# A small Pool instruction added to the per-tile gather routine, with a scratch cell for it, in a three-layer relational graph network kernel

A Trainium2 kernel in raw Bass, reviewed for correctness before it was run.

## The reference

~~~python
import numpy as np
import jax
import jax.numpy as jnp
def _softmax(x, axis=-1):
    return jax.nn.softmax(x, axis=axis)
def _gelu(x):
    return jax.nn.gelu(x, approximate=True)
def _silu(x):
    return jax.nn.silu(x)
def _sigmoid(x):
    return jax.nn.sigmoid(x)
def _layernorm(x, axis=-1, eps=1e-05):
    m = jnp.mean(x, axis=axis, keepdims=True)
    v = jnp.var(x, axis=axis, keepdims=True)
    return (x - m) / jnp.sqrt(v + eps)
def _scatter_add(tgt, idx, src, axis=0):
    return tgt.at[idx].add(src)
def _segment_sum(src, seg, n):
    return jax.ops.segment_sum(src, seg, n)
kernel_name = 'mk_gnn_resnorm_d1_gnn_r16_c835c6'
def setup_inputs(seed: int=0):
    np.random.seed(seed)
    _w = jnp.asarray
    def _rec_inputs():
        import jax
        import jax.numpy as jnp
        _gk = jax.random.key(seed)
        x = -0.0006008 + 1.001 * jax.random.normal(jax.random.fold_in(_gk, 1), (6250, 256), jnp.float32)
        src = jax.random.randint(jax.random.fold_in(_gk, 2), (100000,), 0, 6250, jnp.int32)
        dst = jnp.minimum((6250 * jax.random.uniform(jax.random.fold_in(_gk, 3), (100000,)) ** 2.0).astype(jnp.int32), 99999)
        _o = jnp.argsort(dst, stable=True)
        src = src[_o]
        dst = dst[_o]
        edge_attr_32 = 0.000398968 + 1.00027 * jax.random.normal(jax.random.fold_in(_gk, 11), (100000, 32), jnp.float32)
        edge_type_3 = jax.random.randint(jax.random.fold_in(_gk, 13), (100000,), 0, 3, jnp.int32)
        return (x, src, dst, edge_attr_32, edge_type_3)
    x, src, dst, edge_attr_32, edge_type_3 = _rec_inputs()
    def _L0_gnn_setup():
        import jax, jax.numpy as jnp
        import numpy as np
        N_NODES = 625
        N_EDGES = 10000
        D = 256
        NUM_REL = 3
        NUM_DISTS = 32
        N_LAYERS = 3
        def _gcn_forward(x, edge_index, edge_type, edge_attr, weights, roots, biases, edge_w, edge_b):
            n = x.shape[0]
            src, dst = (edge_index[0], edge_index[1])
            ew = edge_attr @ edge_w + edge_b
            rel_masks = [(edge_type == i).astype(x.dtype) for i in range(NUM_REL)]
            inv_cnt = [1.0 / jnp.maximum(jax.ops.segment_sum(m, dst, num_segments=n), 1.0) for m in rel_masks]
            for l in range(N_LAYERS):
                residual = x
                msg = jax.nn.relu(x[src] * ew)
                out = jnp.zeros((n, D), dtype=x.dtype)
                for i in range(NUM_REL):
                    h = jax.ops.segment_sum(msg * rel_masks[i][:, None], dst, num_segments=n)
                    h = h * inv_cnt[i][:, None]
                    out = out + h @ weights[l, i]
                out = out + x @ roots[l] + biases[l]
                x = residual + jax.nn.relu(out)
            return x
        key = jax.random.key(seed)
        ks = jax.random.split(key, 12)
        s = 1.0 / np.sqrt(D)
        inp = {'x': jax.random.normal(ks[0], (N_NODES, D), dtype=jnp.float32), 'edge_index': jax.random.randint(ks[1], (2, N_EDGES), 0, N_NODES, dtype=jnp.int32), 'edge_type': jax.random.randint(ks[2], (N_EDGES,), 0, NUM_REL, dtype=jnp.int32), 'edge_attr': jax.random.normal(ks[3], (N_EDGES, NUM_DISTS), dtype=jnp.float32), 'weights': jax.random.normal(ks[4], (N_LAYERS, NUM_REL, D, D), dtype=jnp.float32) * s, 'roots': jax.random.normal(ks[5], (N_LAYERS, D, D), dtype=jnp.float32) * s, 'biases': jax.random.normal(ks[6], (N_LAYERS, D), dtype=jnp.float32) * 0.01, 'edge_w': jax.random.normal(ks[7], (NUM_DISTS, D), dtype=jnp.float32) * (1.0 / np.sqrt(NUM_DISTS)), 'edge_b': jax.random.normal(ks[8], (D,), dtype=jnp.float32) * 0.01}
        return inp
    _L0_gnn_all = _L0_gnn_setup()
    _L0_gnn_in = {k: v for k, v in _L0_gnn_all.items() if k in ('weights', 'roots', 'biases', 'edge_w', 'edge_b')}
    del _L0_gnn_all
    return {'x': x, 'src': src, 'dst': dst, 'edge_attr_32': edge_attr_32, 'edge_type_3': edge_type_3, 'L0_gnn_weights': _L0_gnn_in['weights'], 'L0_gnn_roots': _L0_gnn_in['roots'], 'L0_gnn_biases': _L0_gnn_in['biases'], 'L0_gnn_edge_w': _L0_gnn_in['edge_w'], 'L0_gnn_edge_b': _L0_gnn_in['edge_b']}
def reference(x, src, dst, edge_attr_32, edge_type_3, L0_gnn_weights, L0_gnn_roots, L0_gnn_biases, L0_gnn_edge_w, L0_gnn_edge_b):
    import jax
    import jax.numpy as jnp
    def _L0_gnn_ref(x, edge_index, edge_type, edge_attr, weights, roots, biases, edge_w, edge_b):
        import jax, jax.numpy as jnp
        import numpy as np
        N_NODES = 625
        N_EDGES = 10000
        D = 256
        NUM_REL = 3
        NUM_DISTS = 32
        N_LAYERS = 3
        def _gcn_forward(x, edge_index, edge_type, edge_attr, weights, roots, biases, edge_w, edge_b):
            n = x.shape[0]
            src, dst = (edge_index[0], edge_index[1])
            ew = edge_attr @ edge_w + edge_b
            rel_masks = [(edge_type == i).astype(x.dtype) for i in range(NUM_REL)]
            inv_cnt = [1.0 / jnp.maximum(jax.ops.segment_sum(m, dst, num_segments=n), 1.0) for m in rel_masks]
            for l in range(N_LAYERS):
                residual = x
                msg = jax.nn.relu(x[src] * ew)
                out = jnp.zeros((n, D), dtype=x.dtype)
                for i in range(NUM_REL):
                    h = jax.ops.segment_sum(msg * rel_masks[i][:, None], dst, num_segments=n)
                    h = h * inv_cnt[i][:, None]
                    out = out + h @ weights[l, i]
                out = out + x @ roots[l] + biases[l]
                x = residual + jax.nn.relu(out)
            return x
        return _gcn_forward(x, edge_index, edge_type, edge_attr, weights, roots, biases, edge_w, edge_b)
    edge_index = jnp.stack([src, dst])
    x = _layernorm(x + _L0_gnn_ref(x, edge_index, edge_type_3, edge_attr_32, L0_gnn_weights, L0_gnn_roots, L0_gnn_biases, L0_gnn_edge_w, L0_gnn_edge_b), axis=-1)
    return x
_drawn_inputs = setup_inputs
def setup_inputs(seed=0):
    import zlib
    import numpy as np
    out = dict(_drawn_inputs(seed))
    spreads = {}
    factors = {'L0_gnn_biases': 8.0, 'L0_gnn_edge_b': 8.0}
    for name, (base, spread) in spreads.items():
        noise = np.random.default_rng([zlib.crc32(name.encode()), seed]).standard_normal(out[name].shape)
        drawn = base * np.exp(spread * noise) if base else spread * noise
        out[name] = jnp.asarray(drawn.astype(out[name].dtype))
    for name, factor in factors.items():
        out[name] = (out[name] * factor).astype(out[name].dtype)
    return out
~~~

## The kernel before

This version passed the check below.

Parts that the change does not touch are left out, as marked.

~~~python
import concourse.bass as bass
from concourse import mybir
from contextlib import ExitStack
def plan():
    rest = [g for g in range(194) if not 13 <= g < 22]
    order = [rest[i // 2] if i % 2 == 0 else rest[-1 - i // 2] for i in range(len(rest))]
    order += list(range(13, 22)) + [194, 195]
    place = [4 * order.index(j // 4) + j % 4 for j in range(782)]
    def tile(node, way):
        u = min(1.0, max(0.0, node / 6250.0)) ** 0.5
        return min(782.0, max(0.0, 781.25 * u + way * 6 * (100000 * u * (1 - u)) ** 0.5 / 128))
    spans = [(int(tile(128 * k - 32, -1)) if k else 0, min(782, int(tile(128 * (k + 1), 1)) + 1)) for k in range(49)]
    ready = sorted((max(place[a:b]) // 2 + 3, k) for k, (a, b) in enumerate(spans))
    starts, last = [], -4
    for i, (q, k) in enumerate(ready):
        q = max(q, last + (6 if last < 380 else 4 if q < 390 else 2))
        q += q % 2 if q < 390 else 0
        starts.append(q)
        last = q
    first = []
    for g in range(196):
        near = [k for k in range(49) if tile(128 * (k + 1), 1) >= 4 * g]
        first.append(min(near[0] if near else 48, 45))
    return order, place, spans, [k for _, k in ready], starts, first
def block_limits():
    import numpy as np
    _, place, spans, blocks, starts, first = plan()
    limits = np.zeros((2, 7 * 128), np.float32)
    limits[1] = 1e9
    for j in range(782):
        limits[0, j] = 128 * first[j // 4]
        if first[j // 4] + 4 < 49:
            limits[1, j] = 128 * (first[j // 4] + 4) - 32
    for k, q in zip(blocks, starts):
        for j in range(782):
            if place[j] >= 2 * (q - 2):
                if j < spans[k][0]:
                    limits[1, j] = min(limits[1, j], 128 * k - 32)
                else:
                    limits[0, j] = max(limits[0, j], 128 * (k + 1))
    return np.ascontiguousarray(limits.reshape(2, 7, 128).transpose(2, 0, 1))
def gnn_program(nc, x_in, src, dst, edge_attr, edge_type, weights, roots, biases, edge_w, edge_b, due, out):
    F32, F32R, BF16, I32 = mybir.dt.float32, mybir.dt.float32r, mybir.dt.bfloat16, mybir.dt.int32
    ALU = mybir.AluOpType
    ACT = mybir.ActivationFunctionType
    AX = mybir.AxisListType
    DVE = mybir.EngineType.DVE
    N, E, D, R, L = 6250, 100000, 256, 3, 3
    NT = 782
    LAST = E - 128 * (NT - 1)
    NP = NT // 2
    CH = 7
    CL = NT - 128 * (CH - 1)
    WN = 32
    WK = WN * R
    ACC = N * R + WK
    NB = 49
    NLAST = N - 128 * (NB - 1)
    NG = NQ = 196
    XR, SR, TR, AR = 12, 8, 3, 6
    XB, XT, TB = 4, 2, 4
    PAD = 1000000
    BR = 448
    HW = 12
    HIGH = -4096
    x1 = nc.dram_tensor("x1", (N, D), F32).ap()
    x2 = nc.dram_tensor("x2", (N, D), F32).ap()
    attr_t = nc.dram_tensor("attr_t", (NG, 64, 512), F32).ap()
    HR = 128 * R * NB
    sums = nc.dram_tensor("sums", (HR + 128, D), F32).ap()
    xs = [x_in, x1, x2, out]
    order, _, _, blocks, starts, first = plan()
    def rows(k):
        return 128 if blocks[k] < NB - 1 else NLAST
    def tiles_of(g):
        return 4 if g < NG - 1 else NT - 4 * (NG - 1)
    def ring(l, i, depth, per):
        n = l * per + i
        return n % depth, n // depth + 1
    ctx = ExitStack()
    with ctx:
        def sb(name, shape, dt=F32):
            return ctx.enter_context(nc.sbuf_tensor(name, shape, dt))
        def sem(name):
            return ctx.enter_context(nc.semaphore(name))
        def sems(name, n):
            return [sem(f"{name}{i}") for i in range(n)]
        acc = sb("acc", [128, 2, ACC])
        accf = acc[:, :, :].rearrange("p h k -> p (h k)")
        idx = sb("idx", [128, NT], I32)
        kr = sb("kr", [128, NT], BF16)
        lo = sb("lo", [128, NT])
        hb = sb("hb", [128, NT], BF16)
        xg = sb("xg", [128, XR, D])
        S = sb("S", [128, SR, WK])
        at = sb("at", [128, TR, 512], F32R)
        hs = sb("hs", [128, 3, 4, 64])
        W = sb("W", [128, 8, D])
        bias = sb("bias", [128, D])
        wsb = sb("wsb", [128, 2, D], F32R)
        iota = sb("iota", [128, 148], BF16)
        ident = sb("ident", [128, 128])
        oh_a = sb("oh_a", [128, AR, 128], BF16)
        oh_b = sb("oh_b", [128, SR, HW], BF16)
        inv = sb("inv", [128, 147])
        cnt = sb("cnt", [128, 148])
        diff = sb("diff", [128, 128])
        brow = sb("brow", [33, BR], I32)
        base = sb("base", [128, CH])
        duet = sb("duet", [128, 2, CH])
        bad = sb("bad", [128, 2])
        flag = sb("flag", [1, 1], I32)
        mask = sb("mask", [128, 1], I32)
        zcol = sb("zcol", [128, 1])
        ones = sb("ones", [128, 1])
        eps = sb("eps", [128, 1])
        xblk = sb("xblk", [128, XB, D])
        xT = sb("xT", [128, XT, D])
        t = sb("t", [128, TB, D])
        x0b = lo[:, 0:2 * D].rearrange("p (i d) -> p i d", i=2)
        bst = sb("bst", [128, 2, 6])
        mv = sb("mv", [128, 2, 2])
        sd = sb("sd", [128, 2, 1])
        rs = sb("rs", [128, 2, 1])
        nm = duet[:, 0, 0:2].unsqueeze(2)
        P0 = 2 * ACC - 5 * 896 - D
        prep = [accf[:, P0 + 896 * i:P0 + 896 * (i + 1)] for i in range(5)]
        p_src = prep[0].bitcast(I32)
        p_f, p_rel, p_off, p_in = prep[1:5]
        Wf = W[:, :, :].rearrange("p m d -> p (m d)")
        p_dst, p_typ, p_hb = Wf[:, 0:896].bitcast(I32), Wf[:, 896:1792].bitcast(I32), Wf[:, 896:1792]
        p_lo = t[:, :, :].rearrange("p i d -> p (i d)")[:, 0:896]
        p_high = p_src[:, 0:D].bitcast(F32)
        Z = [0, 7200, 25200, 27700, 30300, P0, 2 * ACC]
        p_ew = accf[:, P0 + 5 * 896:P0 + 5 * 896 + D]
        def c3(p):
            return p.rearrange("q (c p) -> q c p", p=128)
        bank = [ctx.enter_context(nc.psum_tensor(f"bank{i}", [128, 512], F32)) for i in range(8)]
        pE = bank[0:2]
        pA = bank[2:4]
        pT = bank[4]
        pH = bank[5]
        pD = bank[6:8]
        s_pad, s_cst, s_id, s_zc, s_one, s_ez = (sem(n) for n in (
            "s_pad", "s_cst", "s_id", "s_zc", "s_one", "s_ez"))
        s_src, s_dst, s_typ, s_ew, s_due = (sem(n) for n in ("s_src", "s_dst", "s_typ", "s_eww", "s_due"))
        s_pf, s_pt, s_pc, s_idx, s_pca, s_wsb = (sem(n) for n in ("s_pf", "s_pt", "s_pc", "s_idx", "s_pca", "s_wsb"))
        s_ch = sem("s_ch")
        s_z0 = sem("s_z0")
        s_flag = sem("s_flag")
        s_g = sems("s_g", XR)
        s_e, s_m, s_r, s_S, s_sc, s_acc = (sem(n) for n in ("s_e", "s_m", "s_r", "s_S", "s_sc", "s_acc"))
        s_an = sems("s_an", 3)
        s_hi, s_lo, s_tr, s_atc = sem("s_hi"), sem("s_lo"), sem("s_tr"), sem("s_atc")
        s_ao = sems("s_ao", TR)
        s_at = sems("s_at", TR)
        s_oh, s_ob, s_cn, s_cm, s_inv, s_df = (sem(n) for n in (
            "s_oh", "s_ob", "s_cn", "s_cm", "s_inv", "s_df"))
        s_w = sem("s_w")
        s_xl = sems("s_xl", XB)
        s_x0 = sems("s_x0", 2)
        s_xt, s_xc, s_d0, s_d1, s_f0, s_f1, s_nm, s_z = (sem(n) for n in (
            "s_xt", "s_xc", "s_d0", "s_d1", "s_f0", "s_f1", "s_nm", "s_z"))
        s_rd, s_ax = sem("s_rd"), sem("s_ax")
        s_dc = sems("s_dc", TB)
        s_st, s_sq, s_no = sem("s_st"), sem("s_sq"), sem("s_no")
        s_xo = sems("s_xo", TB)
        producers = {"load": ("sync", 16), "swdge0": ("gpsimd", 16), "swdge1": ("gpsimd", 16),
                     "swdge2": ("gpsimd", 16), "pool": ("gpsimd", 1), "act": ("scalar", 1),
                     "pe": ("tensor", 1), "dve": ("vector", 1)}
        s_gen = {p: sem(f"s_gen_{p}") for p in producers}
        s_turn = {p: sem(f"s_turn_{p}") for p in ("sync", "gpsimd", "scalar", "tensor", "vector")}
        block = ctx.enter_context(nc.Block())
        def uses(l, i, depth, per):
            return len(range(i, l * per, depth))
        def tile(n):
            return 4 * order[n // 4] + n % 4
        def starting(q, lag):
            return [k for k in range(NB) if starts[k] + lag == q]
        def wide(l, k):
            return l == 0 and k < NB - 4 and starts[k + 1] - starts[k] >= 6
        def turn_step(k):
            return starts[k] - (2 if k < NB - 2 else 4)
        def mix_step(l, k, m):
            if k == NB - 2:
                return starts[k] + (-1, 0, 1, 1)[m]
            if m == 0 and k == NB - 1:
                return turn_step(k) + 2
            return starts[k] + (2 * m if wide(l, k) else 1 + m)
        def products(k, m):
            b = pD[m // 2] if k < NB - 1 else pE[m // 2]
            return b[0:rows(k), 256 * (m % 2):256 * (m % 2) + 256]
        def acc_by(k):
            return min(NT, 2 * (starts[k] - 2))
        def slot(l, j):
            return 4 * ((l * NQ + j // 4) % (SR // 4)) + j % 4
        end = starts[-1] + 16
        G_x, G_sum = xg[:, 0, :], xg[:, 3, :]
        G_w, G_at = xg[0:33, 1, :], xg[0:33, 2, 0:128]
        G_eq, G_eqb, G_tri = xg[:, 4, 0:128], xg[:, 4, 128:256], xg[:, 5, 0:128]
        G_h = xg[:, 6:9, :]
        G_key, G_lo, G_hb, G_bef, G_ok, G_row, G_dump = (xg[:, 9, c:c + 1] for c in range(7))
        G_inv = xg[:, 9, 8:11]
        G_src, G_dst, G_node, G_hi, G_typ = (xg[:, 9, c:c + 1].bitcast(I32) for c in range(12, 17))
        G_one = xg[:, 5, 128:256].bitcast(BF16)[:, 0:147]
        G_an = hs[:, 0, 0, 0:32]
        G_T = t[:, 0:4, :].rearrange("p a (b c) -> p (a b) c", c=128)
        G_t, G_x0, G_xb = xT[:, 0, :], xT[:, 1, :], xblk[:, 0, :]
        G_pk, G_pc = bank[0][:, 256:384], pH[:, 0:147]
        def start_steps():
            return [
                ("load", lambda e, i: e.dma_start(G_w[0:32, :], edge_w)),
                ("load", lambda e, i: e.dma_start(G_w[32:33, :], edge_b.rearrange("(a n) -> a n", a=1))),
                ("dve", lambda e, i: e.memset(G_at[32:33, :], 1.0)),
                ("dve", lambda e, i: e.memset(G_an, 0.0)),
                ("dve", lambda e, i: e.memset(inv[:, :], 0.0)),
                ("pool", lambda e, i: e.memset(G_tri, 1.0)),
                ("pool", lambda e, i: e.affine_select(out=G_tri, in_=G_tri, compare_op=ALU.is_gt, fill=0.0, base=0,
                                                      pattern=[[-1, 128]], channel_multiplier=1)),
                ("pool", lambda e, i: e.iota(G_dump, [[0, 1]], base=HR, channel_multiplier=1,
                                             allow_small_or_imprecise_dtypes=True)),
            ]
        def layer_steps(l):
            half = (HR + 128) // 2
            zero = [("load", lambda e, i, h=h: e.dma_start(
                sums[half * h:half * (h + 1), :].rearrange("(p r) d -> p (r d)", p=128),
                accf[:, 0:half * D // 128])) for h in range(2)]
            return zero + [("load", lambda e, i, r=r: e.dma_start(
                W[:, 2 * r:2 * r + 2, :],
                (weights[l, r] if r < R else roots[l]).rearrange("(h p) o -> p h o", p=128))) for r in range(R + 1)] + [
                ("load", lambda e, i: e.dma_start(bias[:, :], biases[l:l + 1, :].broadcast_to([128, D])))]
        def col(a, i):
            return a[:, i:i + 1] if isinstance(i, int) else a[:, bass.ds(i, 1)]
        def edge_steps(l, n):
            steps = [
                ("load", lambda e, i: e.dma_start(G_an[0:n, :], edge_attr[bass.ds(i * 128, n), :])),
                ("pe", lambda e, i: e.transpose(pT[0:32, 0:128], G_an, ident[:, :])),
                ("act", lambda e, i: e.activation(G_at[0:32, :], pT[0:32, 0:128], ACT.Copy)),
                ("pe", lambda e, i: e.matmul(pE[0][:, 0:256], G_at, G_w, start=True, stop=True)),
                ("dve", lambda e, i: e.tensor_copy(G_src, col(idx, i))),
                ("dve", lambda e, i: e.tensor_copy(G_lo, col(lo, i))),
                ("load", lambda e, i: e.dma_start(G_node[0:n, :], dst[bass.ds(i * 128, n)]
                                                  .rearrange("(p a) -> p a", a=1))),
                ("load", lambda e, i: e.dma_start(G_typ[0:n, :], edge_type[bass.ds(i * 128, n)]
                                                  .rearrange("(p a) -> p a", a=1))),
                ("dve", lambda e, i: e.tensor_scalar(G_hi, G_node, 7, None, ALU.logical_shift_right)),
                ("dve", lambda e, i: e.scalar_tensor_tensor(G_hb, G_hi, 3.0, G_typ, ALU.mult, ALU.add)),
                (f"swdge{l}", lambda e, i: e.indirect_dma_start(
                    out=G_x, out_offset=None, in_=xs[l],
                    in_offset=bass.IndirectOffsetOnAxis(ap=G_src, axis=0))),
                ("dve", lambda e, i: e.tensor_tensor(G_x, G_x, pE[0][:, 0:256], ALU.mult)),
                ("act", lambda e, i: e.activation(G_x, G_x, ACT.Relu)),
                ("dve", lambda e, i: e.scalar_tensor_tensor(G_key, G_hb, 128.0, G_lo, ALU.mult, ALU.subtract)),
                ("dve", lambda e, i: e.tensor_scalar(G_key, G_key, 0.5, None, ALU.add)),
                ("pe", lambda e, i: e.matmul(G_pk, G_key.to_broadcast([128, 128]), ident[:, :],
                                             start=True, stop=True)),
                ("dve", lambda e, i: e.tensor_scalar(G_eq, G_pk, G_key, None, ALU.is_equal)),
                ("dve", lambda e, i: e.tensor_tensor(G_eqb, G_eq, G_tri, ALU.mult)),
                ("dve", lambda e, i: e.tensor_reduce(G_bef, G_eqb, AX.X, ALU.add)),
                ("dve", lambda e, i: e.tensor_scalar(G_ok, G_key, float(HR), None, ALU.is_lt)),
# ... lines 261 to 366 left out
                    eng.wait_ge(s_an[g], 16)
            phase(start_steps())
            for l in range(L):
                phase(layer_steps(l))
                phase(edge_steps(l, 128))
                phase(edge_steps(l, 128), 1, NT - 2)
                phase([("dve", lambda e, i: e.memset(G_node, PAD))])
                phase(edge_steps(l, LAST), NT - 1)
                if l == 0:
                    phase(count_steps())
                phase(node_steps(l, 128), 0, NB - 1)
                phase(node_steps(l, NLAST), NB - 1)
            if name == "sync":
                eng.wait_ge(s_gen["load"], done["load"])
                for l in range(L):
                    eng.wait_ge(s_gen[f"swdge{l}"], done[f"swdge{l}"])
        def both(eng, name, fast):
            eng.wait_ge(s_flag, 4)
            late = eng.value_load(flag[0:1, 0:1], min_val=0, max_val=128 * 128 * CH + 128 * CH)
            with eng.If(late == 0):
                fast()
            with eng.Else():
                general(eng, name)
        @block.sync
        def _(eng):
            eng.wait_ge(s_pad, 3)
            for p, a, s in ((p_src, src, s_src), (p_dst, dst, s_dst), (p_typ, edge_type, s_typ)):
                eng.dma_start(c3(p)[:, 0:CH - 1, :],
                              a[0:128 * 128 * (CH - 1)].rearrange("(c q p) -> q c p", q=128, p=128)).then_inc(s, 16)
                eng.dma_start(c3(p)[0:CL - 1, CH - 1, :],
                              a[128 * 128 * (CH - 1):128 * (NT - 1)].rearrange("(q p) -> q p", p=128)).then_inc(s, 16)
                eng.dma_start(c3(p)[CL - 1:CL, CH - 1, 0:LAST],
                              a[128 * (NT - 1):E].rearrange("(q p) -> q p", q=1)).then_inc(s, 16)
            eng.wait_ge(s_ez, 1)
            for i in range(2):
                eng.dma_start(p_ew[32 * i:32 * i + 32, :], edge_w).then_inc(s_ew, 16)
            eng.dma_start(p_ew[64:65, :], edge_b.rearrange("(a n) -> a n", a=1)).then_inc(s_ew, 16)
            eng.dma_start(duet[:, :, :], due).then_inc(s_due, 16)
            def load_weights(l):
                eng.wait_ge(s_pca, 4)
                if l:
                    eng.wait_ge(s_rd, NB * l)
                for i in range(R):
                    eng.dma_start(W[:, 2 * i:2 * i + 2, :],
                                  weights[l, i].rearrange("(h p) o -> p h o", p=128)).then_inc(s_w, 16)
                eng.dma_start(W[:, 6:8, :], roots[l].rearrange("(h p) o -> p h o", p=128)).then_inc(s_w, 16)
                eng.dma_start(bias[:, :], biases[l:l + 1, :].broadcast_to([128, D])).then_inc(s_w, 16)
            def load_attr(g):
                if g >= 3:
                    eng.wait_ge(s_tr, g - 2)
                if g < NG - 1:
                    eng.dma_start(hs[:, g % 3, :, 32:64], edge_attr[512 * order[g]:512 * (order[g] + 1), :]
                                  .rearrange("(j p) d -> p j d", p=128)).then_inc(s_an[g % 3], 16)
                else:
                    eng.dma_start(hs[:, g % 3, 0, 32:64], edge_attr[512 * g:512 * g + 128, :]).then_inc(s_an[g % 3], 16)
                    eng.dma_start(hs[0:LAST, g % 3, 1, 32:64], edge_attr[128 * (NT - 1):E, :]).then_inc(s_an[g % 3], 16)
            def keep_attr(g):
                w = 128 * tiles_of(g)
                eng.wait_ge(s_atc, g + 1)
                eng.dma_start(attr_t[g, :, 0:w], at[0:64, g % TR, 0:w].bitcast(F32)).then_inc(s_ao[g % TR], 16)
            def reload_attr(l, g):
                G = l * NG + g
                eng.wait_ge(s_e, l * NP + 2 * max(0, g - TR + 1))
                w = 128 * tiles_of(g)
                eng.dma_start(at[0:64, G % TR, 0:w].bitcast(F32), attr_t[g, :, 0:w]).then_inc(s_at[G % TR], 16)
            def load_x(l, k):
                K, n = NB * l + k, rows(k)
                if K >= XB:
                    eng.wait_ge(s_rd, K - XB + 1)
                eng.dma_start(xblk[0:n, K % XB, :], xs[l][128 * blocks[k]:128 * blocks[k] + n, :]).then_inc(s_xl[K % XB], 16)
            def load_x0(k):
                n = rows(k)
                if k >= 2:
                    eng.wait_ge(s_ax, k - 1)
                eng.dma_start(x0b[0:n, k % 2, :], x_in[128 * blocks[k]:128 * blocks[k] + n, :]).then_inc(s_x0[k % 2], 16)
            def store(l, k):
                K, n = NB * l + k, rows(k)
                if l < L - 1:
                    eng.wait_ge(s_rd, K + 1)
                else:
                    eng.wait_ge(s_no, k + 1)
                eng.dma_start(xs[l + 1][128 * blocks[k]:128 * blocks[k] + n, :], t[0:n, K % TB, :]).then_inc(s_xo[K % TB], 16)
            for g in range(3):
                load_attr(g)
            def fast():
                for l in range(L):
                    late = (13, 9, 15)[l]
                    for q in range(-4, end):
                        if l == 0 and q % 2 == 0:
                            if 3 <= q // 2 + 4 < NG:
                                load_attr(q // 2 + 4)
                            if 0 <= q // 2 < NG:
                                keep_attr(q // 2)
                        if l and q % 2 == 0 and q // 2 + 2 < NG:
                            reload_attr(l, q // 2 + 2)
                        if q == 0:
                            for i in range(TB if l else 0):
                                eng.wait_ge(s_xo[i], 16 * uses(l, i, TB, NB))
                            if l == 0:
                                load_weights(l)
                            for k in range(XB):
                                load_x(l, k)
                            if l == L - 1:
                                load_x0(0)
                                load_x0(1)
                        if q == 8 and l:
                            load_weights(l)
                        for k in starting(q, 8 if l else 12):
                            if k + XB < NB:
                                load_x(l, k + XB)
                        for k in starting(q, 9):
                            if l == L - 1 and k + 2 < NB:
                                load_x0(k + 2)
                        for k in starting(q, late):
                            store(l, k)
                    if l == 0:
                        for i in range(TR):
                            eng.wait_ge(s_ao[i], 16 * uses(1, i, TR, NG))
                for i in range(TB):
                    eng.wait_ge(s_xo[i], 16 * uses(L, i, TB, NB))
            both(eng, "sync", fast)
        @block.gpsimd
        def _(eng):
            eng.memset(c3(p_src)[:, CH - 1, :], 0).then_inc(s_pad, 1)
            eng.memset(c3(p_dst)[:, CH - 1, :], PAD).then_inc(s_pad, 1)
            eng.memset(c3(p_typ)[:, CH - 1, :], 0).then_inc(s_pad, 1)
            eng.memset(zcol[:, :], 0.0).then_inc(s_zc, 1)
            eng.memset(p_ew, 0.0).then_inc(s_ez, 1)
            eng.memset(ident[:, :], 0.0).then_inc(s_id, 1)
            eng.wait_ge(s_id, 1)
            eng.affine_select(out=ident[:, :], in_=ident[:, :], compare_op=ALU.not_equal, fill=1.0,
                              base=0, pattern=[[-1, 128]], channel_multiplier=1).then_inc(s_id, 1)
            eng.iota(iota[:, :], [[1, 148]], base=-1, channel_multiplier=0,
                     allow_small_or_imprecise_dtypes=True).then_inc(s_cst, 1)
            eng.memset(ones[:, :], 1.0).then_inc(s_cst, 1)
            eng.memset(mask[:, :], HIGH).then_inc(s_cst, 1)
            eng.memset(eps[:, :], 1e-5).then_inc(s_cst, 1)
            eng.memset(accf[:, Z[0]:Z[1]], 0.0).then_inc(s_z0, 1)
            def gather(l, j):
                n = l * NT + j
                if n >= XR:
                    eng.wait_ge(s_sc, 2 * ((n - XR) // 2 + 1))
                eng.indirect_dma_start(
                    out=xg[:, n % XR, :], out_offset=None, in_=xs[l],
                    in_offset=bass.IndirectOffsetOnAxis(ap=idx[:, tile(j):tile(j) + 1], axis=0)).then_inc(s_g[n % XR], 16)
            eng.wait_ge(s_idx, 2)
            for j in range(XR):
                gather(0, j)
            eng.memset(diff[:, :], 0.0).then_inc(s_df, 1)
            for i, (fill, b) in enumerate(((0.5, 0), (-0.5, 1), (0.5, -127))):
                eng.wait_ge(s_df, i + 1)
                eng.affine_select(out=diff[:, :], in_=diff[:, :], compare_op=ALU.not_equal, fill=fill,
                                  base=b, pattern=[[-1, 128]], channel_multiplier=1).then_inc(s_df, 1)
            eng.memset(accf[:, Z[4]:Z[5]], 0.0).then_inc(s_z0, 1)
            eng.wait_ge(s_pc, 3)
            eng.memset(accf[:, Z[5]:Z[6]], 0.0).then_inc(s_z0, 1)
            def fast():
                for l in range(L):
                    if l:
                        for i in range(TB):
                            eng.wait_ge(s_xo[i], 16 * uses(l, i, TB, NB))
                    for j in range(0 if l else XR, NT):
                        gather(l, j)
            both(eng, "gpsimd", fast)
        @block.scalar
        def _(eng):
            eng.wait_ge(s_zc, 1)
            for a in range(Z[1], Z[2], 6000):
                eng.activation(accf[:, a:a + 6000], zcol[:, 0:1].to_broadcast([128, 6000]), ACT.Copy).then_inc(s_z0, 1)
            def copies(dstn, b0, b1):
                eng.activation(dstn[:, 0:512], b0[:, 0:512], ACT.Copy).then_inc(s_pca, 1)
                eng.activation(dstn[:, 512:NT], b1[:, 0:NT - 512], ACT.Copy).then_inc(s_pca, 1)
            def high(g):
                eng.wait_ge(s_an[g % 3], 16 * (g // 3 + 1) + (16 if g == NG - 1 else 0))
                eng.activation(hs[:, g % 3, :, 0:32].bitcast(F32R), hs[:, g % 3, :, 32:64], ACT.Copy).then_inc(s_hi, 1)
            def attr_copy(g):
                w = 128 * tiles_of(g)
                eng.wait_ge(s_tr, g + 1)
                if g >= TR:
                    eng.wait_ge(s_e, 2 * (g - TR + 1))
                    eng.wait_ge(s_ao[g % TR], 16 * (g // TR))
                eng.activation(at[0:64, g % TR, 0:w], pT[0:64, 0:w], ACT.Copy).then_inc(s_atc, 1)
            eng.wait_ge(s_pt, 2)
            copies(lo, bank[4], bank[5])
            high(0)
            eng.activation(accf[:, Z[3]:Z[4]], zcol[:, 0:1].to_broadcast([128, Z[4] - Z[3]]),
                           ACT.Copy).then_inc(s_z0, 1)
            eng.wait_ge(s_pt, 5)
            copies(hb, bank[6], bank[7])
            attr_copy(0)
            def root(k):
                par, n = k % 2, rows(k)
                eng.wait_ge(s_st, k + 1)
                eng.activation(sd[0:n, par, :], mv[0:n, par, 1:2], ACT.Sqrt, bias=eps[0:n, :]).then_inc(s_sq, 1)
            def norm(k):
                K, par, n = NB * (L - 1) + k, k % 2, rows(k)
                eng.wait_ge(s_nm, k + 1)
                eng.activation(t[0:n, K % TB, :], t[0:n, K % TB, :], ACT.Identity, scale=rs[0:n, par, :],
                               bias=nm[0:n, par, :]).then_inc(s_no, 1)
            def fast():
                for l in range(L):
                    for q in range(-6, end):
                        Q = l * NP + q
                        if 0 <= q < NP:
                            eng.wait_ge(s_m, Q + 1)
                            v = xg[:, (2 * Q) % XR:(2 * Q) % XR + 2, :]
                            eng.activation(v, v, ACT.Relu).then_inc(s_r, 1)
                        if l == 0 and q % 2 == 0 and 1 <= (q + 2) // 2 < NG:
                            attr_copy((q + 2) // 2)
                        for k in [k for k in range(NB) if q == turn_step(k) + 1]:
                            K, n = NB * l + k, rows(k)
                            eng.wait_ge(s_xt, K + 1)
                            if K >= XT:
                                eng.wait_ge(s_d0, K - XT + 1)
                            eng.activation(xT[:, K % XT, :].rearrange("p (h n) -> p h n", h=2)[:, :, 0:n],
                                           pT[:, 0:256].rearrange("p (h n) -> p h n", h=2)[:, :, 0:n],
                                           ACT.Copy).then_inc(s_xc, 1)
                        if l == 0 and q % 2 == 0 and 1 <= (q + 6) // 2 < NG:
                            high((q + 6) // 2)
                        if l == 0 and 0 <= q + 1 < NP:
                            for j in (2 * q + 2, 2 * q + 3):
                                if j >= AR:
                                    eng.wait_ge(s_sc, j - AR + 1)
                                eng.activation(oh_a[:, j % AR, :], iota[:, 1:129], ACT.Sign,
                                               bias=lo[:, tile(j):tile(j) + 1]).then_inc(s_oh, 1)
                        if l < L - 1:
                            for k in starting(q, 5 if l else 7):
                                eng.wait_ge(s_d1, NB * l + k + 1)
                                a = 384 * blocks[k]
                                b = a + 384 if blocks[k] < NB - 1 else ACC
                                eng.activation(acc[:, :, a:b], zcol[:, 0:1].unsqueeze(2)
                                               .to_broadcast([128, 2, b - a]), ACT.Copy).then_inc(s_z, 1)
                        else:
                            for k in starting(q, 11):
                                root(k)
                            for k in starting(q, 14):
                                norm(k)
            both(eng, "scalar", fast)
        @block.tensor
        def _(eng):
            eng.wait_ge(s_id, 2)
            def turn(p, b0, b1):
                for c in range(CH):
                    q = 128 if c < CH - 1 else CL
                    b = b0 if c < 4 else b1
                    last = eng.transpose(b[:, 128 * (c % 4):128 * (c % 4) + q], c3(p)[0:q, c, :], ident[0:q, 0:q])
                last.then_inc(s_pt, 1)
            eng.wait_ge(s_pf, 1)
            turn(p_f, bank[0], bank[1])
            eng.wait_ge(s_pf, 2)
            turn(p_lo, bank[4], bank[5])
            eng.wait_ge(s_pf, 3)
            turn(p_rel, bank[2], bank[3])
            eng.wait_ge(s_idx, 2)
            eng.wait_ge(s_pf, 4)
            eng.wait_ge(s_cst, 2)
            for c in range(CH):
                eng.matmul(bank[c // 4][0:1, 128 * (c % 4):128 * (c % 4) + 128], base[:, c:c + 1], ident[:, :],
                           start=True, stop=True)
            eng.matmul(bank[1][0:1, 510:511], bad[:, 0:1], ones[:, :], start=True, stop=False)
            eng.matmul(bank[1][0:1, 510:511], bad[:, 1:2], ones[:, :], start=False, stop=True).then_inc(s_pt, 1)
            eng.wait_ge(s_pf, 5)
            turn(p_hb, bank[6], bank[7])
            turned = [0]
            def attr_turn(g):
                eng.wait_ge(s_lo, g + 1)
                eng.wait_ge(s_atc, g)
                eng.wait_ge(s_xc, turned[0])
                for i in range(tiles_of(g)):
                    last = eng.transpose(pT[0:64, 128 * i:128 * i + 128], hs[:, g % 3, i, :], ident[:, :])
                last.then_inc(s_tr, 1)
            eng.wait_ge(s_pca, 2)
            attr_turn(0)
            eng.wait_ge(s_pc, 2)
            eng.wait_ge(s_pca, 4)
            eng.wait_ge(s_wsb, 2)
            eng.wait_ge(s_one, 1)
            def edge_weights(l, q):
                Q = l * NP + q
                g = q // 2
                sl, times = ring(l, g, TR, NG)
                if q % 2 == 0:
                    if l == 0:
                        eng.wait_ge(s_atc, g + 1)
                    else:
                        eng.wait_ge(s_at[sl], 16 * (times - uses(1, sl, TR, NG)))
                if Q >= 2:
                    eng.wait_ge(s_m, Q - 1)
                if l and q == 0:
                    eng.wait_ge(s_f0, NB * l)
                    eng.wait_ge(s_f1, NB * l)
# ... lines 658 to 663 left out
            def collect(l, q):
                V = l * NP + q
# ... lines 666 to 747 left out
        def _(eng):
# ... lines 749 to 824 left out
            def add_sums(l, q, i):
                V = l * NP + q
# ... lines 827 to 911 left out
            def fast():
                for l in range(L):
                    todo = {}
                    for q in range(-6, end):
                        Q = l * NP + q
# ... lines 917 to 956 left out
_INS = ["x", "src", "dst", "edge_attr_32", "edge_type_3", "L0_gnn_weights", "L0_gnn_roots", "L0_gnn_biases",
        "L0_gnn_edge_w", "L0_gnn_edge_b"]
def kernel(**inputs):
# ... lines 960 to 965 left out
    for name in _INS:
        a = _np.ascontiguousarray(inputs[name])
        arrays[f"in_{name}_dram"] = a
        args.append(nc.dram_tensor(f"in_{name}_dram", a.shape, _mybir.dt.from_np(a.dtype), kind="ExternalInput").ap())
    due = block_limits()
    arrays["in_due_dram"] = due
    args.append(nc.dram_tensor("in_due_dram", due.shape, _mybir.dt.float32, kind="ExternalInput").ap())
    out = nc.dram_tensor("out_0_dram", (6250, 256), _mybir.dt.float32, kind="ExternalOutput").ap()
# ... lines 974 to 977 left out
~~~

## The change

The gather of source-node rows is a long run of indirect DMAs issued back to back from the Pool queue, 782 per layer over three layers. This version follows each of them with a one-element Pool `memset` into its own scratch tensor `between`, so that consecutive gathers are separated by a short engine instruction. The scratch value is never used, and no semaphore count or buffer ring changes.

~~~diff
--- before.py
+++ after.py
@@ -111,8 +111,9 @@
         bad = sb("bad", [128, 2])
         flag = sb("flag", [1, 1], I32)
         mask = sb("mask", [128, 1], I32)
         zcol = sb("zcol", [128, 1])
+        between = sb("between", [1, 1])
         ones = sb("ones", [128, 1])
         eps = sb("eps", [128, 1])
         xblk = sb("xblk", [128, XB, D])
         xT = sb("xT", [128, XT, D])
@@ -508,8 +509,9 @@
                     eng.wait_ge(s_sc, 2 * ((n - XR) // 2 + 1))
                 eng.indirect_dma_start(
                     out=xg[:, n % XR, :], out_offset=None, in_=xs[l],
                     in_offset=bass.IndirectOffsetOnAxis(ap=idx[:, tile(j):tile(j) + 1], axis=0)).then_inc(s_g[n % XR], 16)
+                eng.memset(between[:, :], 0.0)
             eng.wait_ge(s_idx, 2)
             for j in range(XR):
                 gather(0, j)
             eng.memset(diff[:, :], 0.0).then_inc(s_df, 1)
~~~

## The check

The check is the build for the chip, then a run in the instruction-level simulator with its race detector on. The run must end, and the outputs must be finite and agree with the reference within bounds. The ways it can end:

A. it passes
B. a data race: two accesses to the same memory (SBUF, PSUM or DRAM) that nothing orders, a PSUM bank conflict among them
C. a semaphore race: a wait that different increments can meet, or an increment or clear that is not ordered with a wait and can change what the wait sees
D. deadlock or hang: instructions wait on each other for ever, whether the build finds the cycle, the simulator stops, or the run times out
E. NaN or inf turns up in an output or on the way
F. wrong values: finite, but they differ from the reference by more than the check allows
G. a read of memory that was never written or still holds another tile's data, or an access out of bounds
H. the build refuses the kernel: no space, an operand or instruction that the hardware rules do not allow, or a check of the builder such as low-precision accumulation
I. the chip stops the program with an error

## The review, before the run

The change adds `between = sb("between", [1, 1])` and, at the end of `gather`, `eng.memset(between[:, :], 0.0)`. Everything else is text that passed, so the review covers what these two lines touch.

**Who touches `between`.** Only Pool writes it, and nothing reads it. No alias covers it: `x0b`, `nm`, `prep`, `Wf` and the `G_*` views are cut from other named tensors. Write-read and read-write conflicts are therefore impossible, and the value cannot reach an output.

**Write after write on Pool.** This place deserves the least trust. `gather` runs 12 times before the branch, 770 times more in layer 0 and 782 times in each of layers 1 and 2. That makes 2346 memsets of the same four bytes, with no `then_inc` and no wait on the previous one.

Elsewhere the kernel does wait on its own engine. `eng.wait_ge(s_id, 1)` precedes the `affine_select` on `ident`, and `eng.wait_ge(s_df, i + 1)` precedes each one on `diff`. Those instructions read what the previous one wrote, whereas here only writes meet.

The Trainium skill ("GPSIMD Engine Reference") says the hazard between Pool instructions is reading partitions that a different Q7 core wrote. It also says each core takes the next instruction after finishing its own share. Partition 0 always belongs to core 0, so these writes land in program order, and all of them store 0.0. A detector that demands a semaphore for every same-engine overlap would still report the second gather's memset. No visible line shows another bare Pool overwrite that passed, so this risk stays open.

**Semaphores.** The memset increments nothing. `s_g[n % XR]` still gains 16 per gather, and the ring wait `2 * ((n - XR) // 2 + 1)` on `s_sc` is untouched. `s_df` still counts 1 to 4 from the `diff` memset and its three selects. No wait can be met by a new increment.

**Deadlock.** A memset with no wait always finishes. It delays the Pool stream but adds no edge between engines, so it closes no cycle. Pool still reaches `both`, where it waits for `s_flag`.

**The gather itself.** The memset touches neither `xg` nor `idx`, so it needs no DMA completion. Reuse of an `xg` slot is still ordered by `s_sc` before the next DMA to it.

**Space.** SBUF is nearly full. `acc` takes 2 × 18846 × 4 = 150768 bytes per partition, and all the tensors together take 212448. Rounding each up to 32 bytes gives about 212800 before the change and 212832 after. The limit is 212992, being 224 KiB less the 16 KiB descriptor scratch that the Trainium skill ("SBUF — State Buffer") gives. That leaves 160 bytes.

Constants that the builder allocates itself would come out of this margin. Placing `nm` inside `duet` shows that bytes were once scarce. It most likely fits, but not by much.

**Shifted addresses.** Tensors declared after `between` may move by 4 or 32 bytes. fp32 alignment holds, and views are relative to their own tensors.

**Operand legality.** It is a one-partition fp32 memset, in SBUF on Pool like the kernel's other Pool memsets. It involves no PSUM, and the bounds are exact.

**Uninitialised reads and numerics.** `between` is never read. No arithmetic path changes, so values stay as before.

**The general path.** It does not call `gather`. The 12 early calls before the branch do run, but their memsets are independent of that path.

Chances: A 56%, B 29%, C 1%, D 2%, E 1%, F 1%, G 1%, H 8%, I 1%.

Forecast: A

## The result

The version failed with a data race.

~~~text
RaceCondition: Single-core race (core 0)
WRITE(between) without proper synchronization with prior op WRITE(between) which is Pool instruction #19, but this WRITE is only synchronized with Pool instructions through #12.
Prior Instruction I-2807 :  PL Memset out=[dt.float32@between_set:[[1, 1], [1, 1]]] mode=Const constant=0 
Current Instruction I-2811 :  PL Memset out=[dt.float32@between_set:[[1, 1], [1, 1]]] mode=Const constant=0 
~~~

## The repair

A later version passed the same check. Against the failing version:

~~~diff
--- before.py
+++ after.py
@@ -142,18 +142,19 @@
         pT = bank[4]
         pH = bank[5]
         pD = bank[6:8]
         s_pad, s_cst, s_id, s_zc, s_one, s_ez = (sem(n) for n in (
             "s_pad", "s_cst", "s_id", "s_zc", "s_one", "s_ez"))
         s_src, s_dst, s_typ, s_ew, s_due = (sem(n) for n in ("s_src", "s_dst", "s_typ", "s_eww", "s_due"))
         s_pf, s_pt, s_pc, s_idx, s_pca, s_wsb = (sem(n) for n in ("s_pf", "s_pt", "s_pc", "s_idx", "s_pca", "s_wsb"))
         s_ch = sem("s_ch")
         s_z0 = sem("s_z0")
+        s_bt = sem("s_bt")
         s_flag = sem("s_flag")
         s_g = sems("s_g", XR)
         s_e, s_m, s_r, s_S, s_sc, s_acc = (sem(n) for n in ("s_e", "s_m", "s_r", "s_S", "s_sc", "s_acc"))
         s_an = sems("s_an", 3)
         s_hi, s_lo, s_tr, s_atc = sem("s_hi"), sem("s_lo"), sem("s_tr"), sem("s_atc")
         s_ao = sems("s_ao", TR)
         s_at = sems("s_at", TR)
         s_oh, s_ob, s_cn, s_cm, s_inv, s_df = (sem(n) for n in (
             "s_oh", "s_ob", "s_cn", "s_cm", "s_inv", "s_df"))
@@ -504,19 +505,21 @@
             eng.memset(eps[:, :], 1e-5).then_inc(s_cst, 1)
             eng.memset(accf[:, Z[0]:Z[1]], 0.0).then_inc(s_z0, 1)
             def gather(l, j):
                 n = l * NT + j
                 if n >= XR:
                     eng.wait_ge(s_sc, 2 * ((n - XR) // 2 + 1))
                 eng.indirect_dma_start(
                     out=xg[:, n % XR, :], out_offset=None, in_=xs[l],
                     in_offset=bass.IndirectOffsetOnAxis(ap=idx[:, tile(j):tile(j) + 1], axis=0)).then_inc(s_g[n % XR], 16)
-                eng.memset(between[:, :], 0.0)
+                if n:
+                    eng.wait_ge(s_bt, n)
+                eng.memset(between[:, :], 0.0).then_inc(s_bt, 1)
             eng.wait_ge(s_idx, 2)
             for j in range(XR):
                 gather(0, j)
             eng.memset(diff[:, :], 0.0).then_inc(s_df, 1)
             for i, (fill, b) in enumerate(((0.5, 0), (-0.5, 1), (0.5, -127))):
                 eng.wait_ge(s_df, i + 1)
                 eng.affine_select(out=diff[:, :], in_=diff[:, :], compare_op=ALU.not_equal, fill=fill,
                                   base=b, pattern=[[-1, 128]], channel_multiplier=1).then_inc(s_df, 1)
             eng.memset(accf[:, Z[4]:Z[5]], 0.0).then_inc(s_z0, 1)
~~~

## Which parts matter

Each of these was run through the same check:

- only the part of the repair at lines 151 to 151 (from `s_flag = sem("s_flag")`) of the failing version: failed with a data race, as before

## Why

The fault is one line at the end of `gather`: `eng.memset(between[:, :], 0.0)`. Every call writes the same four bytes. The write increments no semaphore, and among the first 12 calls no wait stands between it and the next call's write.

The early calls show it most plainly. After `eng.wait_ge(s_idx, 2)`, the loop `for j in range(XR): gather(0, j)` runs with `XR` = 12 and n from 0 to 11. The only wait inside `gather` sits under `if n >= XR:`, so none of these 12 calls executes it. The Pool stream is therefore DMA, memset, DMA, memset, with no wait at all from the second memset to the twelfth. The DMA's `then_inc(s_g[n % XR], 16)` belongs to the DMA, which is issued before the memset, so it says nothing about that memset having finished.

The message fits this. Both parties are Pool memsets of `between` storing 0. The earlier is Pool instruction #19, while the later is known to follow Pool instructions only through #12. The detector does not take program order on Pool as completion order. The knowledge reaching #12 presumably comes from waits on other semaphores, and the only printed Pool waits before the loop are those on `s_id` and `s_idx`. The rule for numbering Pool instructions is not shown, and part of what leads to `s_idx` is in lines left out. Which two of the memsets are named, and which instruction is #12, stay unsettled.

In the repair, two edits in `gather` remove the race:

- `eng.memset(between[:, :], 0.0).then_inc(s_bt, 1)` makes each memset's completion visible.
- `if n:` with `eng.wait_ge(s_bt, n)` makes memset n wait for n increments.

The count is exact. `n = l * NT + j` runs 0, 1, 2, … without a gap: 12 early calls, 770 more in layer 0, and 782 in each of layers 1 and 2, the last n being 2345. When memset n is reached, memsets 0 to n−1 are the only sources of `s_bt`, so `s_bt >= n` means that all of them have finished. At n = 0 there is nothing to wait for. If the general path is taken, only the 12 early calls run, and none waits for more than 11.

The declaration `s_bt = sem("s_bt")` is needed by both edits but orders nothing. The run with it alone failed as before. No run shows the increment without the wait, but an increment that nobody waits for orders nothing either (not run). Every line of the repair belongs to it.

The repair gives a true completion order, so it does more than hide the report. That order protects no value, because nothing reads `between` and every write stores 0.0. Its cost in Pool time is not shown. Removing the memset altogether would also remove the pair, at the price of the separation between gathers; the version before, which has no such memset, passed the check.

## On a chip

Most likely only the checker objects. By the code, all writes store 0.0 and nothing reads `between`, so their order cannot change any result. The Trainium skill ("GPSIMD Engine Reference") warns of a Pool instruction reading partitions that another core wrote, whereas this cell lies in partition 0, which one core serves; no chip run is shown.

## The review in hindsight

The review found the right conflict, one memset of `between` against an earlier one, and wrote that a strict detector "would still report the second gather's memset", then forecast A with 29% on B.

The step that went wrong rests on "Those instructions read what the previous one wrote, whereas here only writes meet." That sentence is true of the code, but letting it weigh for A assumed that the detector may treat write after write on Pool more leniently than read after write. The argument from core 0 and equal values answers what a chip would do, but the check is a race detector, whose question is whether anything orders the two writes.

The printed code pointed the other way. Each other Pool overwrite of the same bytes in the printed fast-path code stands behind a wait. The selects on `ident` and `diff` wait for their predecessor's increment, and the clear of `accf[:, Z[5]:Z[6]]`, which covers the earlier memsets of `p_ew` and of part of `p_src`, comes after `eng.wait_ge(s_pc, 3)`. The three Pool clears of `accf` by `Z` take separate ranges. The review itself noted that no bare Pool overwrite was known to have passed. With no increment on the memset and no wait in the first 12 calls, that should have put B first.

Its statements on semaphores and deadlock hold. The run also got past the build, so the SBUF margin was no obstacle.

## What to carry to other kernels

In hand-synchronised code, a scratch cell that is written repeatedly and never read is still shared memory to the race detector, even when Pool alone makes every write and the value is constant. When an instruction that writes the same bytes on every trip is added inside a loop, ask what tells its next trip that the previous trip's write has finished; here that took an increment on the write and a wait whose count matches every trip. Judge a same-engine overlap by the rule of the check first, and by harm on a chip separately.
